# A change to a kernel

A Trainium2 kernel in Tile for eight cores. Each change is traced through the code before it is run; then its result is given, and at the end why.

## The inputs

From the reference program:

~~~python
kernel_name = 'mk_macaron_d1_jaxref_r8_ecfd3b'
~~~

The reference program's inputs, by name, type and shape, before any split over the cores:

~~~text
L0_attn_x: bfloat16 [8, 256, 128]
L0_attn_Wq: bfloat16 [512, 128]
L0_attn_Wk: bfloat16 [512, 128]
L0_attn_Wv: bfloat16 [1024, 128]
L0_attn_Wg: bfloat16 [1024, 128]
L0_attn_Wo: bfloat16 [128, 1024]
L0_attn_gn_weight: bfloat16 [1024]
L0_attn_gn_bias: bfloat16 [1024]
L0_ffn_ln1_g: bfloat16 [128]
L0_ffn_ln1_b: bfloat16 [128]
L0_ffn_w_qkv: bfloat16 [128, 384]
L0_ffn_b_qkv: bfloat16 [384]
L0_ffn_w_o: bfloat16 [128, 128]
L0_ffn_b_o: bfloat16 [128]
L0_ffn_ln2_g: bfloat16 [128]
L0_ffn_ln2_b: bfloat16 [128]
L0_ffn_gate_w: bfloat16 [128, 8]
L0_ffn_gate_b: bfloat16 [8]
L0_ffn_W1: bfloat16 [8, 128, 512]
L0_ffn_b1: bfloat16 [8, 512]
L0_ffn_W2: bfloat16 [8, 512, 128]
L0_ffn_b2: bfloat16 [8, 128]
~~~

## The kernel

This version passes the check below. Parts that the changes do not touch are left out, as marked.

~~~python
from types import SimpleNamespace
import numpy as np
import ml_dtypes
import concourse.bass as bass
import concourse.tile as tile
from concourse import mybir
F32 = mybir.dt.float32
BF = mybir.dt.bfloat16
I32 = mybir.dt.int32
AF = mybir.ActivationFunctionType
ALU = mybir.AluOpType
AX = mybir.AxisListType
# ... lines 13 to 15 left out
CF = 0.25
KB = 1.0 / (128.0 * CF)
# ... lines 18 to 37 left out
def kernel(tc, ins, outs):
    nc = tc.nc
    out = outs[0]
    I = {k.replace("L0_", ""): v for k, v in ins.items()}
    with tc.sbuf_pool(name="w", bufs=1) as W, tc.sbuf_pool(name="act", bufs=1) as P, \
# ... lines 43 to 47 left out
            return PA.tile([128, 1024], dt, tag="A", name=f"pa{cnt[0]}")
        def pb(dt=F32, n=512):
            cnt[0] += 1
            return PB.tile([128, n], dt, tag="B", name=f"pb{cnt[0]}")
# ... lines 52 to 54 left out
        def wt(shape, dt, name):
            return W.tile(shape, dt, name=name)
        with tc.manual_schedule():
            body(nc, tc, I, W, R2, RH, pa, pb, sb, wt)
# ... lines 59 to 62 left out
                    cc.remote_dma_broadcast_einops(every[:, :, a, :], x3[:, 128 * a:128 * a + 128],
                                                   remote_sem=cc.sems[a], repeat="R p f -> S p R f")
                for a in range(2):
                    cc.wait_inc(cc.sems[a], 16, acquire=[every[:, :, a, :]])
        nc.sync.dma_start(out=out[:, :, :].rearrange("r (p a) d -> p r a d", a=2), in_=every[:])
def body(nc, tc, I, W, R2, RH, pa, pb, sb, wt):
    V, S, G, T = nc.vector, nc.scalar, nc.gpsimd, nc.tensor
    with tc.manual_schedule():
        S.preload_act_table_set("natural_log_exp_and_others")
        tab_d = nc.inline_tensor(_tables(), name="tab_d")
        x0 = wt([128, 2, 128], BF, "x0")
        vb = wt([128, 8], BF, "vb")
        vg = wt([8, 2, 128], BF, "vg")
# ... lines 76 to 82 stand in the diff
        gb_bc = wt([128, 8], BF, "gb_bc")
        b2r = wt([8, 128], BF, "b2r")
        nv = wt([128, 8, 128], BF, "nv")
        wqT = wt([128, 2, 2, 512], BF, "wqT")
        wgT = wt([128, 1024], BF, "wgT")
        tab = wt([128, 4, 2, 2, 256], BF, "tab")
        woT = wt([128, 8, 128], BF, "woT")
        def ld(dst, src):
            nc.sync.dma_start(out=dst, in_=src)
        def ldv(c0, name, n=1):
            nc.sync.dma_start(out=vb[:, c0:c0 + n], in_=I[name].rearrange("(c p) -> p c", p=128),
                              allow_slow_non_contiguous=True)
        def ldt(dst, name):
            nc.sync.dma_start_transpose(out=dst, in_=I[name][:, :])
        def ldw1(e, n):
            e = slice(e, e + n)
            nc.sync.dma_start(out=w1[:, e], in_=I["ffn_W1"][e].rearrange("e d f -> d e f"))
# ... lines 100 to 109 stand in the diff
        def ldtab(ot):
            nc.sync.dma_start(out=tab[:, ot].rearrange("p b c t -> p (b c t)"), in_=tab_d[:, 1024 * ot:1024 * ot + 1024])
        ones = wt([128, 128], BF, "ones")
        m16 = wt([128, 16], BF, "m16")
        ident = wt([128, 128], BF, "ident")
        epsc = wt([128, 2], F32, "epsc")
        warm = wt([128, 512], BF, "warm")
        M4 = wt([128, 4, 128], BF, "M4")
        m4 = wt([128, 4], BF, "m4")
        cen = wt([128, 128], BF, "cen")
        identf = wt([128, 128], F32, "identf")
        cmask = wt([128, 128], BF, "cmask")
        sel = wt([128, 8, 128], BF, "sel")
        ebig = wt([128, 8, 128], BF, "ebig")
        v9s = [wt([128, 2, 16, 9], BF, f"v9_{i}") for i in range(2)]
        safes = [wt([128, 2, 128], BF, f"safe{i}") for i in range(2)]
        V.memset(ones[:], 1.0)
        def c_m16():
            G.affine_select(out=m16[:], in_=ones[:, 0:16], pattern=[[-8, 16]], compare_op=ALU.is_ge, fill=0.0, base=0,
                            channel_multiplier=1)
            G.affine_select(out=m16[:], in_=m16[:], pattern=[[8, 16]], compare_op=ALU.is_ge, fill=0.0, base=7,
                            channel_multiplier=-1)
        def c_id():
            G.affine_select(out=ident[:], in_=ones[:], pattern=[[-1, 128]], compare_op=ALU.is_equal, fill=0.0, base=0,
                            channel_multiplier=1)
# ... lines 135 to 140 stand in the diff
            V.tensor_reduce(out=m4[:], in_=m16[:].rearrange("p (g j) -> p j g", j=4), axis=AX.X, op=ALU.max)
            V.tensor_copy(M4[:], m4[:].unsqueeze(2).to_broadcast([128, 4, 128]))
        def heat(n):
            if n:
                wp = pb()
                T.matmul(wp[:], lhsT=warm[:, 0:128], rhs=warm[:], start=True, stop=True)
        vc = wt([128, 7], F32, "vc")
        def col(i):
            return vc[:, i:i + 1]
        def c_vb():
            V.tensor_copy(vc[:, 0:5], vb[:, 0:5])
        def c_v9(n):
            G.memset(v9s[n][:], 1.0)
        def c_idf():
            G.tensor_copy(identf[:], ident[:])
        def c_cen():
            G.tensor_scalar_add(cen[:], ident[:], -1.0 / 128)
        def c_lc():
            G.tensor_copy(vc[:, 5:7], vb[:, 5:7])
            G.tensor_scalar_mul(bkb[:], vb[:, 6:7], KB)
            G.tensor_scalar(LC[:], cen[:], col(5), bkb[:], ALU.mult, ALU.add)
        def c_cb(i):
            c = (4, 6, 7)[i]
            G.tensor_copy(cb_[:, i, :], vb[:, c:c + 1].to_broadcast([128, 128]))
        def c_safe(n):
            G.memset(safes[n][:], 0.0)
        def c_gwg():
            G.tensor_scalar_mul(gwg[:], gw_b[:], col(5))
        def c_ebig():
            G.memset(ebig[:], 0.0)
            G.memset(ebig[:].rearrange("p h c -> p (h c)")[:, 0:1024:129], 1.0 / 128)
        def c_sel():
            G.affine_select(out=sel[:], in_=ones[:].unsqueeze(1).to_broadcast([128, 8, 128]),
                            pattern=[[-1, 8], [0, 128]], compare_op=ALU.is_equal, fill=0.0, base=0,
                            channel_multiplier=1)
        def c_cmask():
            G.affine_select(out=cmask[:], in_=ones[:], pattern=[[1, 128]], compare_op=ALU.is_ge, fill=0.0, base=0,
                            channel_multiplier=-1)
        def copy(eng, dst, src, bias=None):
            if eng is S:
                S.copy(dst, src) if bias is None else S.activation(dst, src, AF.Identity, bias=bias)
            else:
                eng.tensor_copy(dst, src) if bias is None else eng.tensor_scalar_add(dst, src, bias)
        w1a = wt([128, 8, 512], BF, "w1a")
        LC = wt([128, 128], BF, "LC")
        bkb = wt([128, 1], F32, "bkb")
        gwg = wt([128, 8], F32, "gwg")
        bobs = wt([128, 264], F32, "bobs")
        bobc, bob, gbb = bobs[:, 0:128], bobs[:, 128:256], bobs[:, 256:264]
        woc = wt([128, 128], BF, "woc")
        cb_ = wt([128, 3, 128], BF, "colb")
# ... lines 192 to 200 stand in the diff
        def woce(eng):
            copy(eng, woc[:], pp["woc"][:, 0:128])
        def smallm():
            pp["small"] = ps = pb()
            T.matmul(ps[:, 0:128], lhsT=cb_[:, 0, :], rhs=woc[:], start=True, stop=False)
            T.matmul(ps[:, 0:128], lhsT=cb_[:, 2, :], rhs=cen[:], start=False, stop=True)
            T.matmul(ps[:, 128:256], lhsT=cb_[:, 0, :], rhs=wo_f[:], start=True, stop=False)
            T.matmul(ps[:, 128:256], lhsT=cb_[:, 2, :], rhs=ident[:], start=False, stop=True)
            T.matmul(ps[:, 256:264], lhsT=cb_[:, 1, :], rhs=gw_b[:], start=True, stop=False)
            T.matmul(ps[:, 256:264], lhsT=ident[:], rhs=gb_bc[:], start=False, stop=True)
        def smalle(eng):
            copy(eng, bobs[:], pp["small"][:, 0:264])
# ... lines 213 to 216 left out
        def rotw(w, s, eng):
            o = wqT[:, w, 0, :].rearrange("p (b s i) -> p b s i", s=2, i=32)
            r = wqT[:, w, 1, :].rearrange("p (b s i) -> p b s i", s=2, i=32)
            copy(eng, r[:, :, s, :], o[:, :, 1 - s, :])
        def wvm(half):
            pp["wv", half] = ps = pb()
            for h in range(4):
                T.matmul(ps[:, 128 * h:128 * h + 128], lhsT=nv[:, 4 * half + h, :], rhs=cen[:], start=True, stop=True)
        def wve(half, eng):
            copy(eng, wvT[:, 4 * half:4 * half + 4, :].rearrange("p a b -> p (a b)"), pp["wv", half][:])
        def gnm():
            pp["gn"] = ps = pb(BF, 1024)
            for i in range(2):
                T.transpose(ps[:, 8 * i:8 * i + 8], vg[:, i, :], ident[0:8, 0:8])
        def gne(eng):
            copy(eng, gnc[:].rearrange("p a b -> p (a b)"), pp["gn"][:, 0:16])
        def wosc(i, k, eng):
            hs = slice(4 * k, 4 * k + 4)
            dst = (wow, wob)[i]
            eng.tensor_tensor(out=dst[:, hs], in0=woT[:, hs],
                              in1=gnc[:, i, hs].unsqueeze(2).to_broadcast([128, 4, 128]), op=ALU.mult)
# ... lines 238 to 246 left out
        def ffn(xin, n, last):
            q_ = lambda a: slice(128 * a, 128 * a + 128)
# ... lines 249 to 263 left out
            def rl1():
                rstd(r1[:], mv[:, :, 1])
            def hn(a):
                V.tensor_scalar(h[:, a, :], xin[:, a, :], mv[:, a, 0:1], r2[:, a:a + 1], ALU.subtract, ALU.mult)
            def ht(a):
                hp[a] = pb(BF, 1024)
                T.transpose(hp[a][:, 0:128], h[:, a, :], ident[:])
            def hte(a, eng):
                if eng is S:
                    S.activation(hT[:, q_(a)], hp[a][:, 0:128], AF.Identity, bias=col(1), scale=col(0))
                else:
                    V.tensor_scalar(hT[:, q_(a)], hp[a][:, 0:128], col(0), col(1), ALU.mult, ALU.add)
            def mask_q(a, eng):
                eng.tensor_tensor(out=q4[:, a], in0=M4[:], in1=qs[:, q_(a)].unsqueeze(1).to_broadcast([128, 4, 128]),
                                  op=ALU.mult)
            def qm(a):
                qp[a] = pb()
                T.matmul(qp[a][:, 0:128], lhsT=wqkv[:, 0:128], rhs=hT[:, q_(a)], start=True, stop=True)
# ... lines 282 to 286 left out
            def vm(a):
                if a == 0:
                    qp["v"] = pa()
                T.matmul(qp["v"][:, 512 * a:512 * a + 128], lhsT=hT[:, q_(a)], rhs=wqkv[:, 256:384], start=True,
                         stop=True)
            def xpv(a, eng):
                eng.tensor_scalar(xp[:, a, :], xin[:, a, :], mv[:, a, 0:1], r1[:, a:a + 1], ALU.subtract, ALU.mult)
            def qe(a, eng):
                copy(eng, qs[:, q_(a)], qp[a][:, 0:128], col(2))
            def ke(a, eng):
                copy(eng, kT[:, q_(a)], qp["k"][:, 512 * a:512 * a + 128])
            def ve(a, eng):
                copy(eng, v9[:, a, :, 0:8], qp["v"][:, 512 * a:512 * a + 128].rearrange("p (h d) -> p h d", d=8))
            PT = shared["PT"]
            on = sb([128, 2, 128], BF, "on")
# ... lines 302 to 306 left out
            def sc(c):
                a, hg, kt = c // 4, (c // 2) % 2, c % 2
                sps[c] = sp = pa()
                for i in range(2):
                    g = 2 * hg + i
                    ps = slice(32 * g, 32 * g + 32)
                    T.matmul(sp[:, 512 * i:512 * i + 512], lhsT=kT[ps, q_(kt)],
                             rhs=q4[ps, a].rearrange("p h q -> p (h q)"), start=True, stop=True)
# ... lines 315 to 327 left out
            def avn(a, hg):
                v = avs[a][:, 0:144].rearrange("p (h c) -> p h c", c=9)
                hs = slice(8 * hg, 8 * hg + 8)
                rc = sb([128, 8], F32, "rcf")
                V.reciprocal(rc[:], v[:, hs, 8])
                V.tensor_tensor(out=on[:, a, 64 * hg:64 * hg + 64].rearrange("p (h c) -> p h c", c=8),
                                in0=v[:, hs, 0:8], in1=rc[:].unsqueeze(2).to_broadcast([128, 8, 8]), op=ALU.mult)
            def select(a, hs):
                V.copy_predicated(on[:, a, hs], fl[:, 0:1].to_broadcast([128, hs.stop - hs.start]), safe[:, a, hs])
            bd = {}
            def bound1():
                aq = sb([128, 2], F32, "aq")
                V.tensor_reduce(out=aq[:, 0:1], in_=qs[:], axis=AX.X, op=ALU.max, apply_absolute_value=True)
                V.tensor_reduce(out=aq[:, 1:2], in_=kT[:], axis=AX.X, op=ALU.max, apply_absolute_value=True)
                bd["pr"] = sb([128, 128], BF, "pr")
                V.tensor_scalar(bd["pr"][:], ones[:], aq[:, 0:1], aq[:, 1:2], ALU.mult, ALU.mult)
            def bound2m():
                bd["bp"] = bp = pb()
                T.matmul(bp[:, 0:16], lhsT=bd["pr"][:], rhs=m16[:], start=True, stop=True)
# ... lines 347 to 350 left out
            def fallback():
                rv = nc.values_load(fl[0:1, 0:1], min_val=0, max_val=1)
                with tc.If(rv != 0):
                    with tc.For_i(0, 16) as hd:
# ... lines 355 to 357 left out
                        V.tensor_tensor(out=km[:], in0=kT[:], in1=m16[:, bass.ds(hd, 1)].to_broadcast([128, 256]),
                                        op=ALU.mult)
# ... lines 360 to 384 left out
            def o_e(a, eng):
                copy(eng, oT[:, q_(a)], ops[a][:, 0:128])
            def xpc_(a, eng):
                eng.tensor_tensor(out=xpc[:, a, :], in0=xp[:, a, :], in1=bobc, op=ALU.add)
            def bx_(eng):
                eng.tensor_tensor(out=bx[:], in0=xp[:], in1=bob.unsqueeze(1).to_broadcast([128, 2, 128]), op=ALU.add)
                eng.tensor_scalar_mul(bx[:], bx[:], 0.5)
                eng.tensor_tensor(out=bx[:], in0=bx[:], in1=xin[:], op=ALU.add)
# ... lines 393 to 398 left out
            def sq(a, eng):
# ... lines 400 to 402 left out
                else:
                    ys[a] = sb([128, 128], F32, "ys")
                    V.tensor_copy(ys[a][:], yT[a][:, 0:128])
                    V.tensor_tensor(out=sy[a][:], in0=ys[a][:], in1=ys[a][:], op=ALU.mult)
# ... lines 407 to 409 left out
            def rs(a):
                rb[a] = sb([128, 128], F32, "rb")
                rstd(rb[a][:], yT[a][:, 128:256], 1.0 / 128)
            def hfe(a):
                hf[a] = sb([128, 128], F32, "hf")
                V.tensor_tensor(out=hf[a][:], in0=yT[a][:, 0:128], in1=rb[a][:], op=ALU.mult)
            def hbe(a, eng):
                hb[a] = sb([128, 128], BF, "hb")
                copy(eng, hb[a][:], hf[a][:], CF)
# ... lines 419 to 423 left out
            def gate1(a):
                gt[a] = sb([128, 16], F32, "lg")
                V.tensor_tensor(out=gt[a][:, 0:8], in0=lp[a][:, 256:264], in1=gbb, op=ALU.add)
# ... lines 427 to 431 left out
            def gate2(a):
                em = sb([128, 8], F32, "em")
                V.scalar_tensor_tensor(em[:], gt[a][:, 0:8], gt[a][:, 9:10], ge[a][:, 0:8], ALU.is_ge, ALU.mult)
                den = sb([128, 1], F32, "den")
                V.tensor_scalar(den[:], ge[a][:, 9:10], 2.0, 2.0, ALU.mult, ALU.add)
# ... lines 437 to 441 left out
            def base1(a):
                T.transpose(lp[a][0:8, 128:256], ew[a][:], identf[:])
# ... lines 444 to 449 left out
            def base2(a):
                T.matmul(lp[a][:, 0:128], lhsT=oT[:, q_(a)], rhs=wo_f[:], start=True, stop=False)
                T.matmul(lp[a][:, 0:128], lhsT=ewT[a][:], rhs=b2r[:], start=False, stop=True)
            def base2e(a):
                V.scalar_tensor_tensor(acc[:, a, :], lp[a][:, 0:128], 0.5, bx[:, a, :], ALU.mult, ALU.add)
            up, hid, dn, wh = {}, {}, {}, {}
# ... lines 456 to 459 left out
            def ewbe(u):
                wh[u] = sb([128, 2, 128], BF, "wh")
                V.scalar_tensor_tensor(wh[u][:], wh["p", u][:, 0:256].rearrange("p (e q) -> p e q", e=2), 0.5,
                                       hb[1][:].unsqueeze(1).to_broadcast([128, 2, 128]), ALU.mult, ALU.mult)
            def up_(a, u):
                up[a, u] = p = pa()
                for i in range(2):
                    rhs = wh[u][:, i, :] if a == 1 and u >= 2 else hb[a][:]
                    for j in range(4):
                        T.matmul(p[:, 512 * i + 128 * j:512 * i + 128 * j + 128],
                                 lhsT=w1a[:, 2 * u + i, :].rearrange("p (c j) -> p j c", j=4)[:, j, :], rhs=rhs,
                                 start=True, stop=True)
# ... lines 472 to 480 stand in the diff
                joined = a == 1 and u >= 2
                first = joined and "j" not in dn
                if not joined or first:
                    dn[a, u] = pb()
                    if first:
                        dn["j"] = dn[a, u]
                p = dn["j"] if joined else dn[a, u]
                for i in range(2):
                    for j in range(4):
                        end = j == 3 and (i == 1 and not first)
                        T.matmul(p[:, 0:128] if joined else p[:, q_(i)], lhsT=hid[a, u][:, i, 128 * j:128 * j + 128],
                                 rhs=w2[:, 2 * u + i, j, :], start=(first and i == 0 and j == 0) if joined else j == 0,
                                 stop=end if joined else j == 3)
            res = acc if not last else wt([128, 256], BF, "mine")
            def comb(a, e):
                dst = acc[:, a, :]
                if last and e == 7:
                    dst = res[:, q_(a)]
                V.scalar_tensor_tensor(dst, dn[a, e // 2][:, q_(e % 2)], ew[a][:, e:e + 1], acc[:, a, :], ALU.mult,
                                       ALU.add)
            def fin():
                V.tensor_tensor(out=res[:, q_(1)] if last else acc[:, 1, :], in0=dn["j"][:, 0:128], in1=acc[:, 1, :],
                                op=ALU.add)
            return SimpleNamespace(**locals())
        def retention(x1):
# ... lines 506 to 514 left out
            og = sb([128, 8, 256], BF, "og")
# ... lines 516 to 522 left out
            def hn(a):
                V.tensor_scalar(h[:, a, :], x1[:, a, :], mv[:, a, 0:1], rr[:, a:a + 1], ALU.subtract, ALU.mult)
            def ht(a):
                hp[a] = pb(BF, 1024)
                T.transpose(hp[a][:, 0:128], h[:, a, :], ident[:])
            def hte(a, eng):
                copy(eng, hT[:, a:256:2], hp[a][:, 0:128])
            tmps, rps, sps = {}, {}, {}
            def rotm(ot, w):
                rps[ot, w] = ps = pb()
                for c in range(2):
                    T.matmul(ps[:, 256 * c:256 * c + 256], lhsT=wqT[:, w, c, 128 * ot:128 * ot + 128], rhs=hT[:],
                             start=True, stop=True)
            def rotv(ot, w):
                if ot not in tmps:
                    tmps[ot] = sb([128, 2, 2, 256], BF, "rtmp")
                V.tensor_tensor(out=tmps[ot][:, w], in0=rps[ot, w][:].rearrange("p (c t) -> p c t", c=2),
                                in1=tab[:, ot, w], op=ALU.mult)
            def rota(ot, w, eng):
                eng.tensor_tensor(out=qk[:, ot, w], in0=tmps[ot][:, w, 0, :], in1=tmps[ot][:, w, 1, :], op=ALU.add)
            gps, vps = {}, {}
            def gm(i):
                gps[i] = ps = pb()
                for k in range(2):
                    T.matmul(ps[:, 256 * k:256 * k + 256], lhsT=wgT[:, 256 * i + 128 * k:256 * i + 128 * k + 128],
                             rhs=hT[:], start=True, stop=True)
            def ge(i):
                S.activation(sg[:, 2 * i:2 * i + 2, :].rearrange("p a t -> p (a t)"), gps[i][:], AF.Silu)
            def vm(c, a):
                vps[c, a] = ps = pb()
                T.matmul(ps[:], lhsT=hT[:, 128 * a:128 * a + 128],
                         rhs=wvT[:, 4 * c:4 * c + 4, :].rearrange("p a b -> p (a b)"), start=True, stop=True)
            def ve(c, a, eng):
                copy(eng, vt[:, a, 4 * c:4 * c + 4, :].rearrange("p a b -> p (a b)"), vps[c, a][:])
            def score(ot):
                ps = pa()
                for i in range(2):
                    rs_ = slice(64 * i, 64 * i + 64)
                    T.matmul(ps[:, 512 * i:512 * i + 256], lhsT=qk[rs_, ot, 1, 0:128], rhs=qk[rs_, ot, 0, :],
                             start=True, stop=True)
                for i in range(2):
                    rs_ = slice(64 * i, 64 * i + 64)
                    T.matmul(ps[:, 512 * i + 256:512 * i + 384], lhsT=qk[rs_, ot, 1, 128:256],
                             rhs=qk[rs_, ot, 0, 128:256], start=True, stop=True)
                sps[ot] = ps[:].rearrange("p (h b t) -> p h b t", h=2, b=4)
            def mask(ot, eng):
                dst = ST[:, 2 * ot:2 * ot + 2, 0:3:2, :]
                if eng is V:
                    V.tensor_tensor(out=dst, in0=sps[ot][:, :, 0:3:2, :],
                                    in1=cmask[:].unsqueeze(1).unsqueeze(1).to_broadcast([128, 2, 2, 128]), op=ALU.mult)
                else:
                    S.copy(dst, sps[ot][:, :, 0:3:2, :])
                    for i in range(2):
                        G.affine_select(out=ST[:, 2 * ot + i, 0:3:2, :], in_=ST[:, 2 * ot + i, 0:3:2, :],
                                        pattern=[[0, 2], [1, 128]], compare_op=ALU.is_ge, fill=0.0, base=0,
                                        channel_multiplier=-1)
            def offd(ot, eng):
                copy(eng, ST[:, 2 * ot:2 * ot + 2, 1, :], sps[ot][:, :, 1, :])
            ops = {}
            def outp(ot):
                ps = pb()
                for i in range(2):
                    hd = 2 * ot + i
                    T.matmul(ps[:, 256 * i:256 * i + 256], lhsT=vt[:, 0, hd, :],
                             rhs=ST[:, hd, 0:2, :].rearrange("p a t -> p (a t)"), start=True, stop=True)
                    T.matmul(ps[:, 256 * i + 128:256 * i + 256], lhsT=vt[:, 1, hd, :], rhs=ST[:, hd, 2, :],
                             start=False, stop=True, skip_group_check=True)
                ops[ot] = ps
            def square(ot):
                ps = ops[ot]
                S.activation(sqo[:, 2 * ot:2 * ot + 2, :].rearrange("p a t -> p (a t)"), ps[:], AF.Square)
            def ogm(ot):
                ps = ops[ot]
                V.tensor_tensor(out=og[:, 2 * ot:2 * ot + 2, :].rearrange("p a t -> p (a t)"), in0=ps[:],
                                in1=sg[:, 2 * ot:2 * ot + 2, :].rearrange("p a t -> p (a t)"), op=ALU.mult)
            pvs, r8s, prs = {}, {}, {}
            def var(half, k):
                if k == 0:
                    pvs[half] = pb()
                for hd in (4 * half + 2 * k, 4 * half + 2 * k + 1):
                    T.matmul(pvs[half][:, 0:256], lhsT=ebig[:, hd, :], rhs=sqo[:, hd, :], start=(hd == 4 * half),
                             stop=(hd == 4 * half + 3))
            def rnorm(half):
                lv = sb([128, 256], F32, "lv")
                S.activation(lv[:], pvs[half][:, 0:256], AF.Ln, bias=epsc[:, 0:1])
                r8s[half] = r8 = sb([128, 256], BF, "r8")
                S.activation(r8[:], lv[:], AF.Exp, scale=-0.5)
            def bcast(half):
                prs[half] = pr = pa()
                for k in range(4):
                    T.matmul(pr[:, 256 * k:256 * k + 256], lhsT=sel[:, 4 * half + k, :], rhs=r8s[half][:], start=True,
# ... lines 614 to 623 stand in the diff
                if fst:
                    yp[a] = pb()
                srcs, wts = (sg, wob) if bias else (u, wow)
                for hd in (2 * q, 2 * q + 1):
                    T.matmul(yp[a][:, 0:128], lhsT=srcs[:, hd, a:256:2], rhs=wts[:, hd, :], start=fst,
                             stop=not bias and hd == 7)
                    fst = False
            def fin(a):
                V.tensor_add(x2[:, a, :], yp[a][:, 0:128], x1[:, a, :])
            return SimpleNamespace(**locals())
        A = ffn(x0, 0, False)
        R = retention(A.acc)
        B = ffn(R.x2, 1, True)
        body.x3 = B.res
        c_warm()
# ... lines 639 to 644 stand in the diff
        A.st(1)
# ... lines 646 to 695 stand in the diff
        c_vb()
        A.hte(0, V)
        A.hte(1, V)
        A.km(0)
        A.km(1)
        A.qm(0)
        A.qm(1)
        heat(1)
# ... lines 704 to 724 stand in the diff
        A.sc(2)
# ... lines 726 to 744 stand in the diff
        A.bound2e()
        smalle(V)
# ... lines 747 to 773 stand in the diff
        w1m(4)
        A.avn(1, 0)
        A.hfe(0)
        A.select(1, slice(0, 64))
# ... lines 778 to 816 stand in the diff
        A.dn_(0, 0)
        A.base2e(0)
        A.hbe(1, V)
        A.gate1(1)
        A.act(0, 3, 0)
        A.act(0, 2, 0)
        A.gexp(1)
        A.dn_(0, 3)
        A.up_(1, 0)
        A.act(1, 0, 0)
        A.comb(0, 0)
        A.comb(0, 1)
        A.comb(0, 2)
# ... lines 830 to 888 stand in the diff
        R.hte(1, S)
        heat(1)
        S.preload_act_table_set("silu_and_others")
        wve(0, S)
        R.hte(0, V)
        R.rotm(0, 1)
        R.rotv(0, 1)
        R.rotm(1, 1)
        R.rotm(0, 0)
        R.gm(2)
        R.ge(2)
        R.rotv(0, 0)
        R.rota(0, 0, G)
        R.rota(0, 1, V)
# ... lines 903 to 910 stand in the diff
        R.ve(0, 0, S)
        R.rotv(1, 1)
# ... lines 913 to 918 stand in the diff
        R.ge(3)
        R.ve(0, 1, S)
        R.rotv(2, 0)
        R.mask(0, V)
        R.rota(2, 0, V)
        R.offd(0, V)
        R.rotv(2, 1)
        R.score(1)
        R.offd(1, S)
# ... lines 928 to 959 stand in the diff
        R.square(2)
# ... lines 961 to 991 stand in the diff
        B.rl2(0)
        B.st(1)
# ... lines 994 to 1010 stand in the diff
        B.ve(1, S)
        B.qe(1, S)
        B.ve(0, S)
# ... lines 1014 to 1023 stand in the diff
        B.bound2e()
        B.sc(2)
        B.ex(2)
        B.sc(3)
        B.av(0, 0)
        B.ex(3)
        B.sc(4)
        B.avn(0, 0)
        B.av(0, 1)
        B.fallback()
        B.xpv(0, G)
        B.xpc_(0, V)
        B.avn(0, 1)
        B.select(0, slice(0, 128))
        B.ex(4)
        B.sc(6)
        B.sc(5)
        B.ex(6)
        B.ex(5)
        B.o_T(0)
        B.y_0(0)
        B.o_e(0, V)
        B.y_T(0)
        B.sq(0, S)
# ... lines 1048 to 1057 stand in the diff
        B.up_(0, 0)
        B.gate1(0)
        B.act(0, 0, 0)
        B.gexp(0)
        B.av(1, 1)
# ... lines 1063 to 1134 stand in the diff
~~~

## The check

Each version is built for the chip and then run in the instruction-level simulator with its race detector on. The run must end, and the outputs must be finite and agree with the reference within bounds. A version can fail by a data race, a semaphore race, a deadlock, NaN or inf, wrong values, a read of memory that it has not written, or a refusal by the build. The simulator fills memory that was never written with NaN and refuses most reads of bytes that still belong to an earlier tile. Tile gives a tile its slot at its first write; tiles of one tag take their slots in the order in which the code first writes them, while other ready work may be reordered; a deadlock over slots is found when the kernel is built. The race detector takes semaphore waits and drains, with what follows from them, as order. Queue order serves between TensorE's matmuls and transposes, except in the row-tile case below; on another engine it does not order a compute instruction's write after an earlier compute instruction's read, whatever the distance. It also counts as data races, when nothing orders them, two engines on one PSUM bank and 32-partition quadrant, reads included; two matmuls from different row tiles of one tiling mode into one bank and quadrant; and two Pool instructions in which different Q7 cores both read or both write the same 16 partitions, the cores being counted from each operand's start partition. A wait on an engine's compute instruction covers its earlier compute instructions. Most reads of SBUF or PSUM bytes last written under another tensor's name are refused, padding included.

## Change 1, to the kernel above

~~~diff
--- before.py
+++ after.py
@@ -76,7 +76,7 @@
         wqkv = wt([128, 384], BF, "wqkv")
         w1 = wt([128, 8, 512], BF, "w1")
         w2 = wt([128, 8, 4, 128], BF, "w2")
-        b1b = wt([128, 8, 512], BF, "b1b")
+        b1r = wt([1, 8, 512], BF, "b1r")
         woTf = wt([128, 128], BF, "woTf")
         wo_f = wt([128, 128], BF, "wo_f")
         gw_b = wt([128, 8], BF, "gw_b")
@@ -100,10 +100,8 @@
         def ldw2(e, n):
             e = slice(e, e + n)
             nc.sync.dma_start(out=w2[:, e], in_=I["ffn_W2"][e].rearrange("e (p j) d -> p e j d", j=4))
-        def ldb1(e, n):
-            nc.sync.dma_start(out=b1b[:, e:e + n, :].rearrange("p e f -> p (e f)"),
-                              in_=I["ffn_b1"][e:e + n].rearrange("e f -> (e f)").rearrange("(o n) -> o n", o=1)
-                              .to_broadcast([128, 512 * n]))
+        def ldb1():
+            nc.sync.dma_start(out=b1r[:], in_=I["ffn_b1"].rearrange("(o e) f -> o e f", o=1))
         def ldgb():
             nc.sync.dma_start(out=gb_bc[:],
                               in_=I["ffn_gate_b"].rearrange("(o d) -> o d", o=1).to_broadcast([128, 8]))
@@ -135,6 +133,9 @@
         def c_eps():
             V.memset(epsc[:, 0:1], EPS)
             V.memset(epsc[:, 1:2], EPS * EPS)
+        kbr = wt([1, 128], BF, "kbr")
+        def c_kb():
+            G.memset(kbr[:], KB)
         def c_warm():
             V.memset(warm[:], 0.0)
         def c_M4():
@@ -192,9 +193,10 @@
         pp = {}
         def w1m(e):
             pp["w1", e] = ps = pb()
-            T.matmul(ps[:], lhsT=LC[:], rhs=w1[:, e, :], start=True, stop=True)
-        def w1e(e):
-            V.scalar_tensor_tensor(w1a[:, e, :], b1b[:, e, :], KB, pp["w1", e][:], ALU.mult, ALU.add)
+            T.matmul(ps[:], lhsT=LC[:], rhs=w1[:, e, :], start=True, stop=False)
+            T.matmul(ps[:], lhsT=kbr[:], rhs=b1r[:, e, :], start=False, stop=True)
+        def w1e(e, eng):
+            copy(eng, w1a[:, e, :], pp["w1", e][:])
         def wocm():
             pp["woc"] = ps = pb()
             T.matmul(ps[:, 0:128], lhsT=woTf[:], rhs=cen[:], start=True, stop=True)
@@ -472,9 +474,11 @@
                 hid[a, u] = RH.tile([128, 2, 512], BF, name="hid")
             def act(a, u, split):
                 hflat = hid[a, u][:].rearrange("p e f -> p (e f)")
-                if split:
+                if split == 1:
                     S.activation(hid[a, u][:, 0, :], up[a, u][:, 0:512], AF.Relu)
                     V.tensor_scalar_max(hid[a, u][:, 1, :], up[a, u][:, 512:1024], 0.0)
+                elif split == 2:
+                    V.tensor_scalar_max(hflat, up[a, u][:], 0.0)
                 else:
                     S.activation(hflat, up[a, u][:], AF.Relu)
             def dn_(a, u):
@@ -614,10 +618,14 @@
                              stop=True)
             def unorm(half, k):
                 pr = prs[half]
-                hs = slice(4 * half + 2 * k, 4 * half + 2 * k + 2)
-                V.tensor_tensor(out=u[:, hs, :].rearrange("p a t -> p (a t)"),
-                                in0=og[:, hs, :].rearrange("p a t -> p (a t)"),
-                                in1=pr[:, 512 * k:512 * k + 512], op=ALU.mult)
+                if half == 0:
+                    hs = slice(2 * k, 2 * k + 2)
+                    V.tensor_tensor(out=u[:, hs, :].rearrange("p a t -> p (a t)"),
+                                    in0=og[:, hs, :].rearrange("p a t -> p (a t)"),
+                                    in1=pr[:, 512 * k:512 * k + 512], op=ALU.mult)
+                else:
+                    V.tensor_tensor(out=u[:, 4:8, k:256:2], in0=og[:, 4:8, k:256:2],
+                                    in1=pr[:].rearrange("p (h t) -> p h t", t=256)[:, :, k:256:2], op=ALU.mult)
             yp = [None, None]
             def proj(a, bias, q):
                 fst = yp[a] is None
@@ -639,6 +647,9 @@
         heat(1)
         heat(0)
         c_m16()
+        c_M4()
+        heat(0)
+        heat(1)
         c_v9(0)
         heat(0)
         ld(x0[:], I["attn_x"][0].rearrange("(p a) d -> p a d", a=2))
@@ -646,50 +657,43 @@
         c_eps()
         A.rl2(1)
         heat(1)
-        heat(1)
         A.st(0)
-        c_M4()
         c_id()
-        c_cen()
         A.rl2(0)
-        heat(0)
         heat(0)
         ldv(5, "ffn_ln2_g")
         ldv(7, "ffn_b_o")
+        ldv(2, "ffn_b_qkv", 3)
         ldv(1, "ffn_ln1_b")
         ldv(0, "ffn_ln1_g")
-        ldv(2, "ffn_b_qkv", 3)
-        c_cb(0)
         ld(wqkv[:], I["ffn_w_qkv"][:, :])
         ldw1(0, 4)
+        ldgb()
         ldv(6, "ffn_ln2_b")
         ldt(wqT[:, 0, 0, :], "attn_Wq")
-        ldb1(0, 4)
-        ld(gw_b[:], I["ffn_gate_w"][:, :])
-        ldgb()
+        ldb1()
         ldw1(4, 2)
         ld(wo_f[:], I["ffn_w_o"][:, :])
         ldt(woTf[:], "ffn_w_o")
+        ld(gw_b[:], I["ffn_gate_w"][:, :])
         ldw2(0, 4)
         ldw1(6, 2)
+        ldtab(1)
         ld(nv[:], I["attn_Wv"].rearrange("(a p) i -> p a i", p=128))
-        ldtab(1)
+        ldt(wgT[:], "attn_Wg")
+        ld(b2r[:], I["ffn_b2"][:, :])
+        ld(vg[:, 0, :], I["attn_gn_weight"].rearrange("(a b) -> a b", b=128))
+        ldtab(2)
         ld(vg[:, 1, :], I["attn_gn_bias"].rearrange("(a b) -> a b", b=128))
-        ldt(wgT[:], "attn_Wg")
-        ldb1(4, 2)
-        ld(b2r[:], I["ffn_b2"][:, :])
         ldt(wqT[:, 1, 0, :], "attn_Wk")
         ldtab(0)
         ldw2(4, 4)
-        ldb1(6, 2)
-        ldtab(2)
-        ld(vg[:, 0, :], I["attn_gn_weight"].rearrange("(a b) -> a b", b=128))
         ldt(woT[:], "attn_Wo")
+        c_cen()
         c_cb(2)
         c_lc()
         A.hn(0)
         A.ht(0)
-        A.rl1()
         A.hn(1)
         A.ht(1)
         heat(1)
@@ -704,21 +708,24 @@
         A.vm(0)
         A.vm(1)
         A.ke(1, S)
+        A.rl1()
         A.ke(0, S)
         A.ve(0, S)
         A.ve(1, S)
-        A.xpv(1, V)
         A.qe(0, V)
         A.mask_q(0, V)
         A.qe(1, V)
+        A.bound1()
+        A.xpv(1, V)
         c_cb(1)
+        c_cb(0)
+        A.mask_q(1, G)
         c_safe(0)
-        A.mask_q(1, G)
-        A.bound1()
         heat(1)
         A.sc(0)
         A.ex(0)
         A.sc(1)
+        c_kb()
         w1m(0)
         w1m(1)
         A.ex(1)
@@ -726,19 +733,19 @@
         heat(1)
         A.ex(2)
         A.bound2m()
-        w1e(0)
-        w1e(1)
+        w1e(0, V)
+        w1e(1, V)
         A.sc(3)
         wocm()
         woce(S)
         A.ex(3)
-        heat(1)
         A.av(0, 0)
         heat(1)
         A.xpv(0, V)
         A.avn(0, 0)
         smallm()
         A.sc(4)
+        heat(1)
         A.ex(4)
         A.sc(5)
         A.av(0, 1)
@@ -747,27 +754,27 @@
         c_idf()
         A.fallback()
         ldtab(3)
-        heat(1)
         A.sc(6)
+        heat(1)
         A.ex(5)
-        A.avn(0, 1)
         A.xpc_(0, G)
         c_v9(1)
+        A.xpc_(1, G)
         c_gwg()
-        A.xpc_(1, G)
         A.bx_(G)
+        A.avn(0, 1)
         A.select(0, slice(0, 128))
+        A.sc(7)
         heat(1)
         A.o_T(0)
         A.o_e(0, V)
-        A.sc(7)
         A.y_0(0)
         A.y_T(0)
         A.sq(0, V)
         w1m(3)
         A.av(1, 0)
         A.sumsq(0)
-        w1e(3)
+        w1e(3, V)
         A.ex(6)
         A.ex(7)
         A.rs(0)
@@ -778,39 +785,38 @@
         A.hbe(0, V)
         A.y_0(1)
         A.av(1, 1)
-        heat(1)
         w1m(2)
-        w1e(4)
+        A.avn(1, 1)
+        w1e(4, V)
         A.up_(0, 0)
+        heat(1)
         A.gate_mm(0)
-        heat(0)
-        A.avn(1, 1)
         A.select(1, slice(64, 128))
-        w1e(2)
+        w1e(2, V)
         A.o_T(1)
         w1m(5)
         A.o_e(1, V)
         A.gate1(0)
+        A.up_(0, 1)
+        A.act(0, 1, 0)
         A.gexp(0)
         A.act(0, 0, 0)
         A.y_T(1)
-        A.up_(0, 1)
-        A.act(0, 1, 0)
-        w1e(5)
+        w1e(5, V)
         A.sq(1, V)
         w1m(6)
+        w1m(7)
+        w1e(6, V)
+        w1e(7, V)
+        A.up_(0, 3)
         A.sumsq(1)
-        w1m(7)
         A.up_(0, 2)
         A.rs(1)
         A.dn_(0, 1)
-        w1e(6)
         c_sel()
         A.gate2(0)
         A.base1(0)
         A.base1e(0, S)
-        w1e(7)
-        A.up_(0, 3)
         A.base2(0)
         A.hfe(1)
         A.gate_mm(1)
@@ -830,59 +836,58 @@
         A.comb(0, 3)
         A.dn_(0, 2)
         A.up_(1, 1)
-        gnm()
         A.act(1, 1, 0)
-        gne(S)
         A.gate2(1)
         A.comb(0, 4)
         A.base1(1)
+        gnm()
+        gne(S)
         A.base1e(1, S)
         A.ewbm(2)
         A.ewbe(2)
+        A.base2(1)
         A.ewbm(3)
+        A.comb(0, 5)
         A.ewbe(3)
         A.up_(1, 2)
         A.dn_(1, 0)
-        A.base2(1)
         A.up_(1, 3)
         A.act(1, 2, 0)
         A.dn_(1, 1)
         heat(1)
         wvm(0)
-        A.comb(0, 5)
         A.comb(0, 6)
         A.comb(0, 7)
         R.st(0)
         A.base2e(1)
+        A.comb(1, 0)
         wosc(1, 1, G)
         rotw(1, 1, G)
         c_cmask()
         rotw(0, 0, G)
         c_safe(1)
         wosc(1, 0, G)
-        wosc(0, 0, G)
         c_ebig()
         wosc(0, 1, G)
-        A.comb(1, 0)
-        rotw(0, 1, V)
-        A.act(1, 3, 0)
-        A.dn_(1, 2)
         A.comb(1, 1)
         A.comb(1, 2)
+        A.comb(1, 3)
+        A.act(1, 3, 0)
         R.ln(0)
-        A.comb(1, 3)
         R.hn(0)
+        A.dn_(1, 2)
+        A.dn_(1, 3)
         wvm(1)
-        A.dn_(1, 3)
         R.ht(0)
         A.fin()
+        rotw(0, 1, V)
         R.st(1)
         heat(1)
         R.ln(1)
         wve(1, V)
         R.hn(1)
         rotw(1, 0, G)
-        heat(1)
+        heat(0)
         heat(0)
         R.ht(1)
         heat(1)
@@ -903,8 +908,8 @@
         R.gm(0)
         R.ge(0)
         R.rotm(1, 0)
+        R.gm(1)
         R.rotm(2, 0)
-        R.gm(1)
         R.ge(1)
         R.vm(0, 0)
         R.score(0)
@@ -913,6 +918,7 @@
         R.rotv(1, 0)
         R.rota(1, 1, G)
         R.rota(1, 0, G)
+        wosc(0, 0, G)
         R.gm(3)
         R.vm(0, 1)
         R.rotm(2, 1)
@@ -928,32 +934,32 @@
         S.preload_act_table_set("natural_log_exp_and_others")
         R.rota(2, 1, G)
         R.rotm(3, 1)
+        R.rotm(3, 0)
+        R.vm(1, 0)
         R.outp(0)
         R.vm(1, 1)
-        R.vm(1, 0)
-        R.rotm(3, 0)
         R.ve(1, 0, S)
         R.rotv(3, 1)
         R.mask(1, V)
         R.rotv(3, 0)
         R.rota(3, 0, G)
         R.score(2)
+        R.mask(2, V)
         R.offd(2, V)
         R.square(0)
         R.ve(1, 1, S)
         R.outp(1)
-        R.mask(2, V)
         R.ogm(0)
         R.var(0, 0)
-        R.outp(2)
         R.square(1)
         R.var(0, 1)
         R.rnorm(0)
-        R.rota(3, 1, V)
+        R.rota(3, 1, G)
         R.score(3)
         R.mask(3, V)
         R.ogm(1)
         R.proj(0, 1, 0)
+        R.outp(2)
         R.proj(0, 1, 1)
         R.bcast(0)
         R.offd(3, S)
@@ -961,31 +967,31 @@
         R.outp(3)
         R.square(3)
         R.var(1, 0)
+        R.var(1, 1)
+        R.rnorm(1)
         R.proj(0, 1, 2)
-        R.var(1, 1)
-        R.proj(0, 1, 3)
-        R.rnorm(1)
         R.unorm(0, 0)
         R.ogm(3)
+        R.ogm(2)
         R.unorm(0, 1)
-        R.ogm(2)
+        R.proj(0, 1, 3)
+        R.proj(1, 1, 0)
+        R.proj(1, 1, 1)
         R.proj(0, 0, 0)
-        R.proj(1, 1, 0)
+        R.proj(1, 1, 2)
         R.bcast(1)
+        R.proj(1, 1, 3)
         R.unorm(1, 0)
-        R.proj(1, 1, 1)
-        R.proj(1, 1, 2)
-        R.proj(1, 1, 3)
-        R.unorm(1, 1)
         R.proj(0, 0, 1)
         R.proj(1, 0, 0)
+        heat(1)
+        R.proj(0, 0, 2)
         R.proj(1, 0, 1)
         R.proj(1, 0, 2)
-        heat(1)
-        R.proj(0, 0, 2)
+        R.unorm(1, 1)
         R.proj(0, 0, 3)
+        R.fin(0)
         R.proj(1, 0, 3)
-        R.fin(0)
         R.fin(1)
         heat(1)
         B.st(0)
@@ -994,17 +1000,17 @@
         B.rl2(1)
         B.rl1()
         B.hn(0)
+        B.hn(1)
+        B.ht(1)
         B.ht(0)
-        B.hn(1)
         B.hte(0, V)
-        B.ht(1)
         B.hte(1, V)
+        B.qm(0)
         B.km(0)
-        B.qm(0)
+        B.vm(0)
+        B.vm(1)
         B.km(1)
-        B.vm(0)
-        heat(0)
-        B.vm(1)
+        heat(1)
         B.qm(1)
         B.ke(1, S)
         B.ke(0, S)
@@ -1014,10 +1020,10 @@
         B.mask_q(1, G)
         B.qe(0, V)
         B.mask_q(0, V)
+        heat(1)
         B.sc(0)
         B.ex(0)
         B.sc(1)
-        heat(1)
         B.ex(1)
         B.bound1()
         B.bound2m()
@@ -1048,10 +1054,10 @@
         B.sumsq(0)
         B.rs(0)
         B.av(1, 0)
-        B.xpv(1, V)
         B.avn(1, 0)
         B.hfe(0)
         B.hbe(0, V)
+        B.xpv(1, V)
         B.sc(7)
         B.ex(7)
         B.gate_mm(0)
@@ -1063,72 +1069,73 @@
         B.up_(0, 1)
         B.act(0, 1, 0)
         B.xpc_(1, G)
+        B.avn(1, 1)
+        B.select(1, slice(64, 128))
         B.select(1, slice(0, 64))
         B.bx_(G)
         B.y_0(1)
-        B.avn(1, 1)
-        B.select(1, slice(64, 128))
         B.o_T(1)
         B.up_(0, 2)
         B.o_e(1, V)
         B.gate2(0)
         B.y_T(1)
         B.dn_(0, 0)
-        B.act(0, 2, 0)
         B.sq(1, V)
         B.sumsq(1)
+        B.rs(1)
+        B.act(0, 2, 0)
         B.base1(0)
         B.base1e(0, V)
-        B.rs(1)
         B.hfe(1)
-        B.hbe(1, V)
+        B.hbe(1, G)
         B.up_(0, 3)
         B.base2(0)
         B.gate_mm(1)
         B.dn_(0, 1)
         B.act(0, 3, 0)
-        B.up_(1, 0)
-        B.act(1, 0, 0)
         B.base2e(0)
         B.comb(0, 0)
+        B.comb(0, 1)
+        B.comb(0, 2)
         B.gate1(1)
         B.gexp(1)
-        B.comb(0, 1)
-        B.comb(0, 2)
         B.comb(0, 3)
         B.gate2(1)
         B.dn_(0, 2)
         B.dn_(0, 3)
         B.up_(1, 1)
+        B.base1(1)
+        B.up_(1, 0)
         B.act(1, 1, 0)
-        B.base1(1)
+        B.act(1, 0, 0)
         B.comb(0, 4)
+        B.comb(0, 5)
         B.base1e(1, V)
         B.ewbm(2)
         B.ewbe(2)
         B.ewbm(3)
         B.ewbe(3)
+        B.up_(1, 2)
         B.up_(1, 3)
         B.act(1, 3, 0)
-        B.comb(0, 5)
-        B.dn_(1, 0)
         B.base2(1)
         B.comb(0, 6)
         B.base2e(1)
-        B.up_(1, 2)
+        B.dn_(1, 0)
         B.act(1, 2, 0)
         B.dn_(1, 1)
         B.dn_(1, 3)
         B.dn_(1, 2)
+        heat(1)
+        heat(1)
+        heat(0)
+        B.comb(0, 7)
         B.comb(1, 0)
-        heat(1)
-        heat(1)
-        heat(1)
         B.comb(1, 1)
-        B.comb(0, 7)
         B.comb(1, 2)
         B.comb(1, 3)
+        heat(1)
+        heat(1)
+        heat(0)
+        heat(0)
         B.fin()
-        heat(1)
-        heat(0)
-        heat(1)
~~~

### Trace

1. Hunks, in the diff's order.
 - `b1b` [128,8,512] becomes `b1r` [1,8,512], and `ldb1()` is one load.
 - New `kbr` [1,128], with `c_kb` on Pool.
 - `w1m` gains a second matmul into the same tag "B" tile; `w1e(e, eng)` becomes a copy.
 - `act` gains `split == 2`.
 - `unorm` for half 1 is split by token parity `k` instead of by head pair.
 - Load order changes; `c_M4`, `c_cen`, `c_cb(0)` and `A.rl1` move.
 - A's schedule is reordered over tags "A", "B" and `hid`.
 - R's schedule is reordered (`unorm`, `proj`, `fin`, `wosc`, `outp`).
 - B's schedule is reordered, with `hbe(1, G)`.

2. Bias through TensorE. `T.matmul(ps[:], lhsT=LC[:], rhs=w1[:, e, :], start=True, stop=False)` is followed by `lhsT=kbr[:], rhs=b1r[:, e, :], start=False, stop=True`. Both cover the same 128x512 fp32 bank. The first clears and then sets the written bits, so the second adds, as the Trainium skill's PSUM page states for a matmul without the first flag. KB = 1/(128*0.25) = 1/32 is exact in bf16, so the sum is LC-product + b1/32, the same as the old `scalar_tensor_tensor`. K is 1 at partition 0 for both operands. The K=128 matmul spans the whole array while this one sits on row 0, so they are not two row tiles of one mode. Closed.

3. Who writes `kbr` and `b1r`? `c_kb()` stands directly before `w1m(0)`, and `G.memset(kbr[:], KB)` covers all of [1,128]. `ldb1()` fills [1,8,512] from `"(o e) f -> o e f"` with o=1, so e=8, f=512; the shapes match, and the load is issued before any `w1m`. SBUF: `b1r` takes 8 KiB per partition as `b1b` did, and `kbr` takes 256 bytes. Closed.

4. `w1e(e, V)` reaches `eng.tensor_copy(dst, src)` from PSUM to SBUF on VectorE, which is legal. Every `w1e` call in the diff passes an engine. No printed call uses `split == 2`.

5. Moved setup. `c_M4` follows `c_m16`, its source. `c_cen` follows `c_id` and stands before `c_lc` and `wocm`. `c_cb(0)` reads `vb[:, 4:5]`, loaded by `ldv(2, ..., 3)`, and stands before `smallm`. `A.rl1` now follows `A.ke(1, S)`; the first `xpv` comes after it, following `A.bound1()`. Each read still has its writer ahead of it.

6. Tag "A" in phase A. `sc(7)` now precedes `o_T(0)`; scores 6 and 7 are live and score 5 is freed by the earlier `ex(5)`: two. `up_(0, 3)` then `up_(0, 2)`: two live, after `act(0, 1, 0)` and `act(0, 0, 0)`. A score tile and its neighbour already lived two at a time, so this closes.

7. Tag "B" in phase A. Two-bank "A" tiles live in pairs leave at most four banks for "B". At `w1m(2)`: `yT` of 1, `avs` of 1, w1 tiles 4 and 2, four at most. At `w1m(7)`: `yT` of 1, `lp[0]`, tiles 6 and 7, four. At `heat(1)` after `A.dn_(1, 1)`: `lp[1]`, `dn` (0,3), (1,0), (1,1) are live, so the heat needs a fifth. Can it deadlock? The release is `comb(0, 7)` on VectorE, whose sources are matmuls issued before that heat, so TensorE merely waits. Closed.

8. `hid` in B: 10, 11 and 13 are live at `act(1, 3, 0)`, three. The old order held 02, 03 and 10 together at `act(1, 0, 0)`, so three slots exist. Closed. `hbe(1, G)` reads `hf` and writes `hb`, both in SBUF, so Pool may run it.

9. `unorm` for half 1. With k=0 it writes `u[:, 4:8, 0:256:2]`, with k=1 `u[:, 4:8, 1:256:2]`. The `pr` view [128,4,256] sliced by parity is [128,4,128], matching `og` and `u`, and there is one PSUM input. The instruction is legal. But the meaning of k has changed: before, k=0 gave heads 4,5 at all tokens, and k=1 heads 6,7. Every reader must now wait for its own parity.

10. Readers: `proj(a, bias, q)` uses `lhsT=srcs[:, hd, a:256:2]`, `srcs` being `u` when bias is 0, hd in (2q, 2q+1). Heads 4 to 7 are q=2 and q=3, and parity a needs `unorm(1, a)`. The new tail in code order:
 - `R.unorm(1, 0)`: even tokens, heads 4-7.
 - `R.proj(0, 0, 1)`, `R.proj(1, 0, 0)`: heads 2,3 and 0,1, written by `unorm(0, 1)` and `unorm(0, 0)`.
 - `R.proj(0, 0, 2)`: heads 4,5, even; written.
 - `R.proj(1, 0, 1)`: heads 2,3; written.
 - `R.proj(1, 0, 2)`: heads 4,5, odd: `u[:, 4, 1:256:2]` and `u[:, 5, 1:256:2]`.
 - `R.unorm(1, 1)`: first write of those odd tokens.
 - `R.proj(0, 0, 3)`, `R.fin(0)`, `R.proj(1, 0, 3)`: covered.
 Is there another writer of odd tokens of heads 4,5 in `u`? Half 0 writes heads 0-3 only, and no other printed line writes `u`. So `proj(1, 0, 2)` reads bytes with no writer ahead of it.

11. Could the order be rescued? Dependencies follow the traced order, so the read comes first and `unorm(1, 1)` is a write after it, made to wait for it. No schedule puts the write before this read. The allocation of `u` is left out. If its bytes are fresh they are NaN fill; if its slot served an earlier tile, the read is refused. Either way it is a read of bytes not yet written under `u`. The NaN, if let through, would enter `yp[1]`, `x2` and the output.

12. Remaining places. `wosc(0, 0, G)` moves later but precedes `proj(0, 0, 0)`. `R.rota(3, 1, G)` precedes `R.score(3)`. `var(1, 1)` now directly follows `var(1, 0)`; `yp[0]`, outputs 2 and 3 and the variance tile are four "B" tiles. `dn_(1, 2)` and `dn_(1, 3)` keep their group order. `R.fin(0)` follows the last matmul into `yp[0]`. No further fault.

13. Weighing: the bias path and the slots close. The parity split of `unorm` moved the writer of odd tokens behind `R.proj(1, 0, 2)`, which is certain on every schedule. The forecast is a failure by a read of unwritten bytes of `u`; NaN would be only its consequence.

Verdict before the run: it reads memory that it has not written, or goes out of bounds (chance of passing: 4 in 100).

### Result

The version read memory that it had not written, or went out of bounds.

~~~text
concourse.bass_interp.WorkerFailure: Worker process crashed during simulation: 1 (exit code 1), 2 (exit code 1), 3 (exit code 1), 4 (exit code 1), 5 (exit code 1), 6 (exit code 1), 7 (exit code 1), 8 (exit code 1)
Worker 1 raised RuntimeError: Attempt to read data for sbuf tensor u_27_190 (id: 78) accessed memory that's uninitialized
(The other workers' errors are in this exception's `raised`, and on stderr.)
~~~

## Trying a fix

Step 10 found this fault: the message's `u` is the tensor whose odd tokens of heads 4 and 5 `R.proj(1, 0, 2)` reads ahead of `R.unorm(1, 1)`. The repair must put that writer first; swapping the two lines keeps the parity split and the remaining order.

~~~diff
--- before.py
+++ after.py
@@ -988,6 +988,6 @@
         R.proj(0, 0, 2)
         R.proj(1, 0, 1)
+        R.unorm(1, 1)
         R.proj(1, 0, 2)
-        R.unorm(1, 1)
         R.proj(0, 0, 3)
         R.fin(0)
~~~

Every projection of `u` then follows its writer: quarters 2 and 3 of parity 0 follow `R.unorm(1, 0)`, those of parity 1 follow `R.unorm(1, 1)`. The sources `og` and `prs[1]` are complete before both calls. No tile gains or loses a first write, so slot counts stay as in the version that built. What remains is a second fault, hidden because the simulation stopped here, in phase B or in the bias matmuls; the trace gives little sign of one. Chance of passing: 88 in 100.

The patched version passed the check.

The run confirms the cause and the swap: with `R.unorm(1, 1)` ahead of `R.proj(1, 0, 2)` the check passed, so the forecast's feared second fault did not appear. The patched version was not run on a chip. The patch cures the fault, adds only the order that the data needs, and keeps the parity split. A place anywhere between `R.unorm(1, 0)` and `R.proj(1, 0, 2)` would supply the same writer. No other hunk was tested alone.

## Why change 1 failed

The rule is the check's: most reads, a matmul's among them, must find bytes already written, and Tile takes dependencies in traced order, so a later write is made to follow the read. Before the change both `unorm` calls of half 1 stood ahead of every `proj` that reads heads 4 to 7 of `u`, so the order of those readers did not matter. A chip would be harmed too: by the code, stale bytes would enter `yp[1]`, then `x2`. Not run.

The trace in hindsight. Step 10 decided it by matching each `proj` to the parity its `unorm` writes; both the failing run and the pass of the patched version bear it out.

Step 7's count of four at `w1m(7)` stands: the last printed readers of `yT[0]` and of w1 tile 5, `A.hfe(0)` and `w1e(5, V)`, both come before it. Its "at most four banks" for "B" rests on pool lines left out, as does the slot count behind step 8. Step 8's "so three slots exist" does not follow from the old order: with two slots, the old `B.act(1, 0, 0)` could have waited for `B.dn_(0, 2)`, whose inputs do not depend on it. Step 11 left open fresh or reused bytes; the message says uninitialized.

To carry over. When a change splits a producer along a different axis (here token parity instead of head pair), recheck the slice of every reader placed ahead of its last call against what the calls before that reader now write.
